# A change to a kernel

A Trainium2 kernel in raw Bass. Each change is traced through the code before it is run; then its result is given, and at the end why.

## The inputs

The reference program's inputs, by name, type and shape:

~~~text
x: float32 [64, 128, 256]
ctx_1024: float32 [64, 128, 256]
L0_xattn_igate_w: float32 [4, 768]
L0_xattn_igate_b: float32 [4]
L0_xattn_fgate_w: float32 [4, 768]
L0_xattn_fgate_b: float32 [4]
L0_xattn_out_w: float32 [256]
L0_ffn_weight: float32 [256, 256]
L1_xattn_Wq: float32 [256, 256]
L1_xattn_Wkv: float32 [256, 512]
L1_ffn_w_gate: float32 [1024, 256]
L1_ffn_w_up: float32 [1024, 256]
L1_ffn_w_down: float32 [256, 1024]
~~~

## The kernel

This version passes the check below. Parts that the changes do not touch are left out, as marked.

~~~python
from contextlib import ExitStack
import concourse.bass as bass
from concourse import mybir
P = 128
B = 64
E = 256
NH = 4
DH = E // NH
EC = E // P
GB = 4
NG = B // GB
INNER = 1024
IC = INNER // P
AUG = DH + 1
VG = E + 2 * NH + NH
BANKS = 8
LN_EPS = 1e-5
NORM_EPS = 1e-8
Q_EPS = 1e-5
ROUND = 12582912.0
ALU = mybir.AluOpType
ACT = mybir.ActivationFunctionType
AX = mybir.AxisListType
# ... lines 24 to 26 left out
AHEAD = {"TQ", "TT", "VG", "GA", "MB"}
def uses(*stages):
    per = {"TT": 2, "GA": 1, "MB": 1}
    return [(s, i) for s in stages for i in range(per.get(s, GB))]
STAGES = ("QK", "DX", "TQ", "U", "TT", "T1", "F0", "VG", "T2", "SC", "GA", "WT", "MB", "O")
FIRST = uses(*[s for s in STAGES if s in AHEAD])
BODY = uses(*STAGES)
LAST = uses(*[s for s in STAGES if s not in AHEAD])
ROUNDS = len(BODY) // BANKS
assert len(BODY) % BANKS == 0 and len(FIRST) <= 2 * BANKS
class Banks:
    def __init__(self, order, start, before):
        count = [sum(1 for i in range(start) if i % BANKS == k) for k in range(BANKS)]
        self.at = {}
        for i, use in enumerate(order):
            k = (start + i) % BANKS
            count[k] += 1
            self.at[use] = (k, count[k] + before)
    def __call__(self, stage, i=0):
        return self.at[(stage, i)]
def build(nc, x, ctx_in, ig_w, ig_b, fg_w, fg_b, out_w, w0, wq, wkv, w_gate, w_up, w_down, out):
    with ExitStack() as ctx:
        def sb(name, shape, dt=F32):
            return ctx.enter_context(nc.sbuf_tensor(name, shape, dt))
        def sem(name):
            return ctx.enter_context(nc.semaphore(name))
        ps = [ctx.enter_context(nc.psum_tensor(f"bank{k}", [P, 512], F32)) for k in range(BANKS)]
# ... lines 54 to 56 left out
        before = sb("before", [P, P])
# ... lines 58 to 62 left out
        magic = sb("magic", [P, 1])
        WX = sb("WX", [P, EC, VG])
        WGQ = sb("WGQ", [P, EC, 2 * NH])
        gate_bias = sb("gate_bias", [P, 2 * NH])
        GT = sb("GT", [P, EC, E])
        W0T = sb("W0T", [P, EC, E], F16)
        WGU = sb("WGU", [P, EC, 2, INNER], BF16)
        WD = sb("WD", [P, IC, E], BF16)
        head_scale = sb("head_scale", [P, E])
        mean_abs = sb("mean_abs", [P, 4])
# ... lines 73 to 82 left out
        xg = sb("xg", [P, 2, GB, E])
        cg = sb("cg", [P, 2, GB, E])
# ... lines 85 to 105 left out
        D = sb("D", [P, GB, NH, P])
        C = sb("C", [P, GB, NH, P])
# ... lines 108 to 168 left out
        am_ready = sem("am_ready")
        sstep = sem("sstep")
        spl_ready = sem("spl_ready")
        m_ready = sem("m_ready")
        thr_ready = sem("thr_ready")
        maxed = sem("maxed")
        exped = sem("exped")
        inved = sem("inved")
        FB = 4
        fx = xg
        fst = sb("fst", [P, FB, 6])
        fmv = sb("fmv", [P, FB, 2])
        fve = sb("fve", [P, FB])
        frs = sb("frs", [P, FB])
        fn = qn
        famax = sb("famax", [P, FB])
        fainv = sb("fainv", [P, FB])
        fscale = sb("fscale", [P, FB])
        fs127 = sb("fs127", [P, FB])
        fback = sb("fback", [P, 2, FB, 2])
        fr = hh
        fq = sb("fq", [P, 2, FB, E], BF16)
        fqT = sb("fqT", [P, 2, EC, P], BF16)
        fsil = D[:, :, :, :].rearrange("p b h s -> p (b h s)").rearrange("p (i k n) -> p i k n", i=2, k=2)
        fh = raw[:, :, :].rearrange("p r n -> p (r n)").rearrange("p (i n) -> p i n", i=2)
        fhr = wtmp[:, :, :].rearrange("p r n -> p (r n)").rearrange("p (i n) -> p i n", i=2)
        fhq = sb("fhq", [P, 2, INNER], BF16)
        fhT = sb("fhT", [P, 2, INNER], BF16)
        hmax = sb("hmax", [P, FB])
        hinv = sb("hinv", [P, FB])
        hscale = sb("hscale", [P, FB])
        hback = sb("hback", [P, FB])
        fo = [x3, x1]
        f_in = [sem(f"f_in{p}") for p in range(2)]
        f_out = sem("f_out")
        f_st = sem("f_st")
        f_mv = sem("f_mv")
        f_ve = sem("f_ve")
        f_rs = sem("f_rs")
        f_n = sem("f_n")
        f_am = sem("f_am")
        f_sc = sem("f_sc")
        f_r = sem("f_r")
        f_q = sem("f_q")
        f_sil = sem("f_sil")
        f_g = sem("f_g")
        f_h = sem("f_h")
        f_hm = sem("f_hm")
        f_hs = sem("f_hs")
        f_hr = sem("f_hr")
        f_hq = sem("f_hq")
        fsc1 = sem("fsc1")
        fsc2 = sem("fsc2")
# ... lines 222 to 224 left out
        held = {"dve": sem("held_dve"), "pool": sem("held_pool")}
        def hold(name, eng, semaphore, value):
            eng.wait_ge(semaphore, value)
            eng.sem_inc(held[name], 1)
        block = ctx.enter_context(nc.Block())
        def grp(t, g):
            return t[bass.ds(g * GB, GB), :, :].rearrange("b s e -> s b e")
        def schedule(eng, turn):
            first = Banks(FIRST, 0, 0)
            turn(first, None, 0, 0)
            with eng.Fori(0, NG // 2 - 1) as j:
                for p in range(2):
                    g = 2 * j + p
                    turn(Banks(BODY, len(FIRST), g * ROUNDS), g, g + 1, p)
            turn(Banks(BODY, len(FIRST), (NG - 2) * ROUNDS), NG - 2, NG - 1, 0)
            turn(Banks(LAST, len(FIRST), (NG - 1) * ROUNDS), NG - 1, None, 1)
        def feed_forward(eng, turn):
            turn(0, 0, True, False)
            with eng.Fori(0, NG // 2 - 1) as j:
                for p in range(2):
                    turn(2 * j + p + 1, 1 - p, False, False)
            turn(NG - 1, 1, False, True)
        @block.sync
        def _(sp):
            sp.dma_start(grow[0:NH, :], ig_w).then_inc(wload[0], 16)
            sp.dma_start(grow[NH:2 * NH, :], fg_w).then_inc(wload[0], 16)
            sp.dma_start(brow[:, 0:NH], ig_b.rearrange("(o n) -> o n", o=1)).then_inc(wload[0], 16)
            sp.dma_start(brow[:, NH:], fg_b.rearrange("(o n) -> o n", o=1)).then_inc(wload[0], 16)
            sp.dma_start(orow[:, :], out_w.rearrange("(o n) -> o n", o=1)).then_inc(wload[0], 16)
            sp.dma_start(WX[:, :, 0:E], wkv[:, E:].rearrange("(c p) n -> p c n", p=P)).then_inc(wload[0], 16)
            sp.dma_start(raw[:, 0:2, :], wq.rearrange("(c p) n -> p c n", p=P)).then_inc(wload[1], 16)
            sp.dma_start(raw[:, 2:4, :], wkv[:, 0:E].rearrange("(c p) n -> p c n", p=P)).then_inc(wload[1], 16)
            sp.dma_start(raw[:, 4:6, :], w0.rearrange("(c p) n -> p c n", p=P)).then_inc(wload[2], 16)
            sp.dma_start(xg[:, 0, :, :], grp(x, 0)).then_inc(x_in[0], 16)
            sp.dma_start(cg[:, 0, :, :], grp(ctx_in, 0)).then_inc(c_in[0], 16)
            sp.wait_ge(wpe, 4)
            sp.wait_ge(tern, 1)
            sp.dma_start(raw[:, :, :], w_gate.rearrange("(c p) n -> p c n", p=P)).then_inc(wload[3], 16)
            sp.wait_ge(tern, 2)
            sp.dma_start(raw[:, :, :], w_up.rearrange("(c p) n -> p c n", p=P)).then_inc(wload[4], 16)
            sp.wait_ge(tern, 3)
            sp.dma_start(raw[:, :, :].rearrange("p (c k) n -> p c (k n)", c=2),
                         w_down.rearrange("(c p) n -> p c n", p=P)).then_inc(wload[5], 16)
            def load(g, p):
                if True:
                    sp.wait_ge(x3_ready, GB * g - GB)
                sp.dma_start(xg[:, p, :, :], grp(x, g)).then_inc(x_in[p], 16)
                sp.dma_start(cg[:, p, :, :], grp(ctx_in, g)).then_inc(c_in[p], 16)
            def store(g):
                sp.wait_ge(x3_ready, GB * g + GB)
                sp.dma_start(grp(out, g), x3[:, :, :]).then_inc(x_out, 16)
            sp.dma_start(xg[:, 1, :, :], grp(x, 1)).then_inc(x_in[1], 16)
            sp.dma_start(cg[:, 1, :, :], grp(ctx_in, 1)).then_inc(c_in[1], 16)
            with sp.Fori(0, NG // 2 - 1) as j:
                for p in range(2):
                    g = 2 * j + p
                    sp.wait_ge(x3_ready, GB * g + GB)
                    sp.dma_start(grp(out, g), x3[:, :, :]).then_inc(x_out, 16)
                    sp.dma_start(xg[:, p, :, :], grp(x, g + 2)).then_inc(x_in[p], 16)
                    sp.dma_start(cg[:, p, :, :], grp(ctx_in, g + 2)).then_inc(c_in[p], 16)
            store(NG - 2)
            store(NG - 1)
            sp.wait_ge(x_out, 16 * NG)
            for g in range(2):
                sp.dma_start(fx[:, g, :, :], grp(out, g)).then_inc(f_in[g], 16)
            def turn(g, p, more):
                sp.wait_ge(fclear[7], FB * g + FB + 1)
                sp.dma_start(grp(out, g), fo[p][:, :, :]).then_inc(f_out, 16)
                if more:
                    sp.dma_start(fx[:, p, :, :], grp(out, g + 2)).then_inc(f_in[p], 16)
            turn(0, 0, True)
            with sp.Fori(0, NG // 2 - 2) as j:
                for p in range(2):
                    turn(2 * j + p + 1, 1 - p, True)
            turn(NG - 3, 1, True)
            turn(NG - 2, 0, False)
            turn(NG - 1, 1, False)
            sp.wait_ge(f_out, 16 * NG)
        @block.tensor
        def _(pe):
            pe.wait_ge(consts, 1)
            pe.wait_ge(wprep, 1)
            for c in range(EC):
                pe.transpose(ps[0][:, 8 * c:8 * c + 8], grow[:, c * P:(c + 1) * P], ident[0:8, 0:8])
                mm = pe.transpose(ps[0][:, 16 + 8 * c:24 + 8 * c], gsum[:, c * P:(c + 1) * P], ident[0:8, 0:8])
            mm.then_inc(wpe, 1)
            pe.matmul(ps[1][:, 0:8], ones[0:1, :], brow[:, :], start=True, stop=True)
            pe.matmul(ps[1][:, 128:128 + E], ones[0:1, :], orow[:, :], start=True, stop=True).then_inc(wpe, 1)
            pe.wait_ge(wload[1], 32)
            for w in range(2):
                for r in range(EC):
                    for c in range(EC):
                        mm = pe.transpose(ps[2 + w][:, c * E + r * P:c * E + (r + 1) * P],
                                          raw[:, 2 * w + r, c * P:(c + 1) * P], ident[:, :])
                mm.then_inc(wpe, 1)
            pe.wait_ge(wcopy, 4)
            for f in range(EC):
                for c in range(EC):
                    mm = pe.matmul(ps[4][:, f * E:(f + 1) * E], wtmp[:, 2 + c, f * P:(f + 1) * P],
                                   wtmp[:, c, :], start=(c == 0), stop=(c == EC - 1))
            mm.then_inc(wpe, 1)
            def ternary(n, rows, cols):
                pe.wait_ge(wprep, 2 + n)
                pe.matmul(ps[5][:, n:n + 1], ones[:, :], part_abs[:, n:n + 1],
                          start=True, stop=True).then_inc(wpe, 1)
                pe.wait_ge(tern, n + 1)
                pb = [ps[6][:, :].bitcast(BF16), ps[7][:, :].bitcast(BF16)]
# ... lines 332 to 345 left out
            pe.wait_ge(ready, 3)
            def turn(bank, g, n, par):
                q = (1 - par) if g is not None else 0
                def open_(stage, i=0):
                    k, value = bank(stage, i)
                    pe.wait_ge(clear[k], value)
                    return ps[k]
                def shut(mm, stage, i=0):
                    mm.then_inc(full[bank(stage, i)[0]], 1)
                def moved(stage, i=0):
                    k, value = bank(stage, i)
                    pe.wait_ge(clear[k], value + 1)
# ... lines 358 to 477 left out
            psh = [ps[k][:, :].bitcast(BF16) for k in range(BANKS)]
            def quant_t(i, s, p):
                pe.wait_ge(f_q, i + 1)
                pe.wait_ge(fclear[bTq], i + 1)
                for c in range(EC):
                    mm = pe.transpose(psh[bTq][:, c * P:(c + 1) * P], fq[:, p, s % FB, c * P:(c + 1) * P], ident_h[:, :])
                mm.then_inc(ffull[bTq], 1)
            def gate_up(i, s):
                pe.wait_ge(fclear[bTq], i + 2)
                for half in range(2):
                    for which, k in ((0, bG[half]), (1, bU[half])):
                        pe.wait_ge(fclear[k], i + 1)
                        for c in range(EC):
                            mm = pe.matmul(ps[k][:, :], fqT[:, s % 2, c, :],
                                           WGU[:, c, which, half * 512:(half + 1) * 512],
                                           start=(c == 0), stop=(c == EC - 1))
                        mm.then_inc(ffull[k], 1)
            def down(i, s):
                pe.wait_ge(f_hq, i + 1)
                for half in range(2):
                    k = bH[half]
                    pe.wait_ge(fclear[k], i + 1)
                    for c in range(4):
                        cc = 4 * half + c
                        mm = pe.transpose(psh[k][:, c * P:(c + 1) * P], fhq[:, s % 2, cc * P:(cc + 1) * P], ident_h[:, :])
                    mm.then_inc(ffull[k], 1)
                pe.wait_ge(fclear[bO], i + 1)
                for cc in range(IC):
                    if cc % 4 == 0:
                        pe.wait_ge(fclear[bH[cc // 4]], i + 2)
                    mm = pe.matmul(ps[bO][:, 0:E], fhT[:, s % 2, cc * P:(cc + 1) * P], WD[:, cc, :],
                                   start=(cc == 0), stop=(cc == IC - 1))
                mm.then_inc(ffull[bO], 1)
            quant_t(0, 0, 0)
            def ffn_turn(g, p, first, last):
                for s in range(FB):
                    i = FB * g + s
                    gate_up(i, s)
                    if s < FB - 1:
                        quant_t(i + 1, s + 1, p)
                    elif not last:
                        quant_t(i + 1, 0, 1 - p)
                    if s or not first:
                        down(i - 1, s + 3)
            feed_forward(pe, ffn_turn)
            down(B - 1, 3)
        @block.scalar
        def _(act):
            act.wait_ge(wpe, 1)
            for c in range(EC):
                act.activation(WGQ[:, c, :], ps[0][:, 8 * c:8 * c + 8], ACT.Copy, scale=8.0)
                a = act.activation(WX[:, c, E:E + 8], ps[0][:, 16 + 8 * c:24 + 8 * c], ACT.Copy)
            a.then_inc(wcopy, 1)
            act.wait_ge(wpe, 2)
            act.activation(gate_bias[:, :], ps[1][:, 0:8], ACT.Copy)
            act.activation(head_scale[:, :], ps[1][:, 128:128 + E], ACT.Copy, bias=1.0).then_inc(wcopy, 1)
            for w in range(2):
                act.wait_ge(wpe, 3 + w)
                act.activation(wtmp[:, 2 * w:2 * w + 2, :], ps[2 + w][:, :].rearrange("p (c n) -> p c n", c=2),
                               ACT.Copy).then_inc(wcopy, 1)
            act.wait_ge(wpe, 5)
            act.activation(GT[:, :, :], ps[4][:, :].rearrange("p (c n) -> p c n", c=2), ACT.Copy,
                           scale=1.0 / 16.0).then_inc(wcopy, 1)
            pb = [ps[6][:, :].bitcast(BF16), ps[7][:, :].bitcast(BF16)]
            pe_count = 5
            for n, cols in enumerate((2, 2, 2, 8)):
                pe_count += 1
                for c in range(cols):
                    pe_count += 1
                    act.wait_ge(wpe, pe_count)
                    dst = (W0T[:, c, :] if n == 0 else WGU[:, c, n - 1, :] if n < 3 else WD[:, c, :])
                    act.activation(dst, pb[c % 2][:, 0:(E if n in (0, 3) else INNER)], ACT.Copy).then_inc(wcopy, 1)
            act.wait_ge(wcopy, 19)
            act.sem_inc(ready, 1)
            def turn(bank, g, n, par):
                q = (1 - par) if g is not None else 0
                def filled(stage, i=0):
                    k, value = bank(stage, i)
                    act.wait_ge(full[k], value)
                    return ps[k], clear[k]
                for stage in STAGES:
# ... lines 559 to 597 left out
                    if stage == "T2":
                        for b in range(GB):
                            o, done = filled("T2", b)
                            act.activation(x2T[:, b, :], o[:, 0:E], ACT.Copy).then_inc(done, 1)
                        if n is not None:
                            act.wait_ge(gstep, 4 * n + 3)
                            act.activation(gexp[:, :, :], gabs[:, :, :], ACT.Exp, scale=-1.0).then_inc(g_exp, 1)
                            act.wait_ge(g_exp, n + 1)
                            act.activation(glog[:, :, :], gexp[:, :, :], ACT.Ln, bias=1.0).then_inc(g_log, 1)
                    if stage == "VG" and g is None:
                        act.wait_ge(gstep, 4 * n + 3)
                        act.activation(gexp[:, :, :], gabs[:, :, :], ACT.Exp, scale=-1.0).then_inc(g_exp, 1)
                        act.wait_ge(g_exp, n + 1)
                        act.activation(glog[:, :, :], gexp[:, :, :], ACT.Ln, bias=1.0).then_inc(g_log, 1)
                    if stage == "SC":
                        for b in range(GB):
                            o, done = filled("SC", b)
                            act.wait_ge(maxed, GB * g + b + 1)
                            act.activation(ew[:, b, :], o[:, 0:P], ACT.Exp, bias=negmax[:, b:b + 1],
                                           accum_out=esum[:, b:b + 1]).then_inc(done, 1)
            schedule(act, turn)
            act.sem_inc(phase1, 1)
            act.wait_ge(phase1, 2)
            def fin(k, i):
                act.wait_ge(ffull[k], i + 1)
            def ffn_a(i, s, p):
                fin(0, i)
                act.activation(fqT[:, s % 2, :, :], ps[0][:, :].bitcast(BF16)[:, 0:E].rearrange("p (c t) -> p c t", c=EC),
                               ACT.Copy).then_inc(fclear[0], 1)
                for half in range(2):
                    k = 1 + 2 * half
                    fin(k, i)
                    act.activation(fsil[:, s % 2, half, :], ps[k][:, :], ACT.Silu,
                                   scale=fback[:, p, s % FB, 0:1]).then_inc(fclear[k], 1)
            def ffn_b(i, s):
                act.wait_ge(f_hs, i + 1)
                act.activation(fhr[:, s % 2, :], fh[:, s % 2, :], ACT.Identity, scale=hscale[:, s % FB:s % FB + 1],
                               bias=magic[:, 0:1]).then_inc(f_hr, 1)
                for half in range(2):
                    k = 5 + half
                    fin(k, i)
                    act.activation(fhT[:, s % 2, half * 512:(half + 1) * 512], ps[k][:, :].bitcast(BF16)[:, 0:512],
                                   ACT.Copy).then_inc(fclear[k], 1)
            def ffn_turn(g, p, first, last):
                for s in range(FB):
                    ffn_a(FB * g + s, s, p)
                    if s or not first:
                        ffn_b(FB * g + s - 1, s + 3)
            feed_forward(act, ffn_turn)
            ffn_b(B - 1, 3)
        @block.gpsimd
        def _(pool):
            pool.memset(ident[:, :], 0.0)
            pool.memset(below[:, :], -1.0)
            pool.memset(ident_h[:, :], 0.0)
            pool.memset(upto[:, :], 1.0)
            pool.memset(before[:, :], 1.0)
            pool.memset(minus_half[:, :], -0.5)
            pool.memset(magic[:, :], ROUND)
            pool.memset(ones[:, :], 1.0)
            pool.memset(pick[:, :, :], 0.0)
# ... lines 659 to 663 left out
            for c in range(EC):
                last = pool.memset(WX[:, c, E + 2 * NH:VG], 0.0)
            last.then_inc(sel0, 1)
            pool.wait_ge(sel0, 1)
            pool.memset(below[0:32, 0:1], 0.0)
            pool.memset(below[0:64, 1:2], 0.0).then_inc(sel0, 1)
            pool.wait_ge(sel0, 2)
            for c in range(EC):
                for k in range(2):
                    last = pool.memset(WX[k * DH:(k + 1) * DH, c, E + 2 * NH + 2 * c + k:E + 2 * NH + 2 * c + k + 1],
                                       1.0 / DH)
            last.then_inc(sel0, 1)
            pool.wait_ge(sel0, 3)
            n = 3
# ... lines 678 to 692 left out
            def power(i, group):
                pool.wait_ge(veps[i], group + 1)
                pool.tensor_tensor(rs[i][:, :], ve[i][:, :], minus_half[:, 0:GB], ALU.pow).then_inc(rstd[i], 1)
            def turn(bank, g, n, par):
                q = (1 - par) if g is not None else 0
                if n is not None:
                    power(0, n)
                if g is not None:
                    for b in range(GB):
                        k, value = bank("DX", b)
                        hold("pool", pool, clear[k], value + 1)
                        pool.affine_select(out=D[:, b, :, :], in_=D[:, b, :, :], compare_op=ALU.is_ge, fill=0.0,
                                           base=0, pattern=[[0, NH], [1, P]],
                                           channel_multiplier=-1).then_inc(d_cut, 1)
                    pool.wait_ge(h_var, g + 1)
                    pool.tensor_tensor(hr[:, :], hv[:, :], minus_half[:, :], ALU.pow).then_inc(h_rstd, 1)
                    power(1, g)
                if n is not None:
                    for b in range(GB):
                        k, value = bank("VG", b)
                        pool.wait_ge(clear[k], value + 1)
                        mean = vg[q][:, b, E + 2 * NH:VG].unsqueeze(2).broadcast_to([P, NH, DH])
                        pool.tensor_tensor(vaug[q][:, b, :, 0:DH], cg[:, q, b, :].rearrange("p (h d) -> p h d", h=NH),
                                           mean, ALU.subtract).then_inc(vaug_ready, 1)
                if g is not None:
                    power(2, g)
                if n is not None:
                    hold("pool", pool, am_ready, n + 1)
                    pool.tensor_copy(hi_b[:, :, :], am[:, :, :]).then_inc(sstep, 1)
                    source, part, rest = am, hi_b, r1
                    for k in range(2):
                        hold("pool", pool, sstep, 6 * n + 3 * k + 1)
                        pool.tensor_scalar(rest[:, :, :], part[:, :, :], below[0:96, k:k + 1], None,
                                           ALU.mult).then_inc(sstep, 1)
                        pool.wait_ge(sstep, 6 * n + 3 * k + 2)
                        pool.tensor_tensor(rest[:, :, :], rest[:, :, :], source[:, :, :], ALU.add).then_inc(sstep, 1)
                        hold("pool", pool, sstep, 6 * n + 3 * k + 3)
                        if k == 0:
                            pool.tensor_copy(mid_b[:, :, :], r1[:, :, :]).then_inc(sstep, 1)
                            source, part, rest = r1, mid_b, r2
                    pool.tensor_copy(spl[q][:, :, :], r2[:, :, :]).then_inc(spl_ready, 1)
            schedule(pool, turn)
            def ffn_pow(g):
                pool.wait_ge(f_ve, g + 1)
                pool.tensor_tensor(frs[:, :], fve[:, :], minus_half[:, 0:FB], ALU.pow).then_inc(f_rs, 1)
            def ffn_round(i, s):
                hold("pool", pool, f_hr, i + 1)
                pool.tensor_scalar(fhq[:, s % 2, :], fhr[:, s % 2, :], ROUND, None, ALU.subtract).then_inc(f_hq, 1)
            ffn_pow(0)
            def ffn_turn(g, p, first, last):
                for s in range(FB):
                    if s or not first:
                        ffn_round(FB * g + s - 1, s + 3)
                    if s == 0 and not last:
                        ffn_pow(g + 1)
            feed_forward(pool, ffn_turn)
            ffn_round(B - 1, 3)
        @block.vector
        def _(dve):
            dve.wait_ge(wload[0], 96)
            dve.tensor_tensor(gsum[:, :], grow[:, E:2 * E], grow[:, 2 * E:3 * E], ALU.add).then_inc(wprep, 1)
            chain = [0]
            def link(ins):
                chain[0] += 1
                ins.then_inc(hstep, 1)
                dve.wait_ge(hstep, chain[0])
            pe_count = 5
            for n, (rows, count) in enumerate(((2, E * E), (8, INNER * E), (8, INNER * E), (8, INNER * E))):
                off = 4 if n == 0 else 0
                w = raw[:, off:off + rows, :]
# ... lines 763 to 768 left out
                dve.tensor_reduce(part_abs[:, n:n + 1], w, AX.XY, ALU.add,
                                  apply_absolute_value=True).then_inc(wprep, 1)
                pe_count += 1
                dve.wait_ge(wpe, pe_count)
                link(dve.tensor_scalar(mean_abs[:, n:n + 1], ps[5][:, n:n + 1], 1.0 / count, Q_EPS, ALU.mult, ALU.max))
                link(dve.reciprocal(mean_inv[:, n:n + 1], mean_abs[:, n:n + 1]))
                link(dve.tensor_scalar(t, w, mean_inv[:, n:n + 1], ROUND, ALU.mult, ALU.add))
                link(dve.tensor_scalar(t, t, ROUND, 1.0, ALU.subtract, ALU.min))
# ... lines 777 to 784 left out
            def statistics(i, src, group):
                for b in range(GB):
                    dve.bn_stats(st[i][:, b, :], src[:, b, :]).then_inc(stats[i], 1)
                hold("dve", dve, stats[i], GB * group + GB)
                for b in range(GB):
                    dve.bn_aggr(mv[i][:, b, :], st[i][:, b, :]).then_inc(aggr[i], 1)
                dve.wait_ge(aggr[i], GB * group + GB)
                dve.tensor_scalar(ve[i][:, :], mv[i][:, :, 1], LN_EPS, 64.0 if i == 0 else 1.0,
                                  ALU.add, ALU.mult).then_inc(veps[i], 1)
            def normalise(i, dst, src, group, done):
                dve.wait_ge(rstd[i], group + 1)
                for b in range(GB):
                    dve.tensor_scalar(dst[:, b, :], src[:, b, :], mv[i][:, b, 0:1], rs[i][:, b:b + 1],
                                      ALU.subtract, ALU.mult).then_inc(done, 1)
            def turn(bank, g, n, par):
                q = (1 - par) if g is not None else 0
                def filled(stage, i=0):
                    k, value = bank(stage, i)
                    dve.wait_ge(full[k], value)
                    return ps[k], clear[k]
# ... lines 805 to 808 left out
                if g is not None:
# ... lines 810 to 852 left out
                    for b in range(GB):
                        k, value = bank("T1", b)
                        dve.wait_ge(hi_ready, GB * g + b + 1)
                        dve.tensor_tensor(nlo[:, b, :], ps[k][:, 0:E], nhi[:, b, :],
                                          ALU.subtract).then_inc(clear[k], 1)
                    for b in range(GB):
                        o, done = filled("F0", b)
# ... lines 860 to 865 left out
                if n is not None:
# ... lines 867 to 876 left out
                    dve.tensor_copy(igr[:, :, 0:16].rearrange("p k (b h) -> p k b h", b=GB),
                                    gates[:, :, 0:NH].unsqueeze(1).broadcast_to(rep)).then_inc(g_ready, 1)
                    dve.tensor_scalar(gneg[:, :, :], gneg[:, :, :], 0.0, None, ALU.max).then_inc(gstep, 1)
                    dve.wait_ge(gstep, 4 * n + 4)
                    dve.wait_ge(g_log, n + 1)
                    dve.tensor_tensor(nlf[:, :, 0:16].rearrange("p k (b h) -> p k b h", b=GB),
                                      gneg[:, :, :].unsqueeze(1).broadcast_to(rep),
                                      glog[:, :, :].unsqueeze(1).broadcast_to(rep), ALU.add).then_inc(g_ready, 1)
                if g is not None:
                    for b in range(GB):
                        k, value = bank("SC", b)
                        dve.wait_ge(full[k], value)
                        dve.tensor_reduce(negmax[:, b:b + 1], ps[k][:, 0:P], AX.X, ALU.max,
                                          negate=True).then_inc(maxed, 1)
                if n is not None:
                    k, value = bank("GA")
# ... lines 893 to 895 left out
                    dve.wait_ge(am_ready, n + 1)
                    dve.tensor_tensor(mT[:, :], ncs[0:16, :], am[0:16, 1, :], ALU.subtract).then_inc(m_ready, 1)
                if g is not None:
                    for b in range(GB):
                        o, done = filled("WT", b)
                        dve.tensor_copy(ewT[:, b, :], o[:, 0:P]).then_inc(done, 1)
                    dve.reciprocal(einv[:, :], esum[:, :]).then_inc(inved, 1)
                    dve.wait_ge(inved, g + 1)
                    if not isinstance(g, int) or g > 0:
                        dve.wait_ge(x_out, 16 * g)
                    for b in range(GB):
                        o, done = filled("O", b)
                        dve.scalar_tensor_tensor(out=x3[:, b, :], in0=o[:, 0:E], scalar=einv[:, b:b + 1],
                                                 in1=x2[:, b, :], op0=ALU.mult, op1=ALU.add).then_inc(done, 1)
                    k, value = bank("O", GB - 1)
                    dve.wait_ge(clear[k], value + 1)
                    dve.sem_inc(x3_ready, GB)
            schedule(dve, turn)
            dve.sem_inc(phase1, 1)
            def ffn_norm(g, p, step):
                if step == 0:
                    dve.wait_ge(f_in[p], 8 * (g - p) + 16)
                    for b in range(FB):
                        dve.bn_stats(fst[:, b, :], fx[:, p, b, :]).then_inc(f_st, 1)
                    hold("dve", dve, f_st, GB * g + GB)
                    for b in range(FB):
                        dve.bn_aggr(fmv[:, b, :], fst[:, b, :]).then_inc(f_mv, 1)
                    dve.wait_ge(f_mv, GB * g + GB)
                    dve.tensor_scalar(fve[:, :], fmv[:, :, 1], LN_EPS, None, ALU.add).then_inc(f_ve, 1)
                if step == 1:
                    dve.wait_ge(f_rs, g + 1)
                    for b in range(FB):
                        dve.tensor_scalar(fn[:, b, :], fx[:, p, b, :], fmv[:, b, 0:1], frs[:, b:b + 1],
                                          ALU.subtract, ALU.mult).then_inc(f_n, 1)
                    dve.wait_ge(f_n, GB * g + GB)
                    dve.tensor_reduce(famax[:, :], fn[:, :, :], AX.X, ALU.max,
                                      apply_absolute_value=True).then_inc(f_am, 1)
                if step == 2:
                    dve.wait_ge(f_am, g + 1)
                    dve.tensor_scalar(fscale[:, :], famax[:, :], Q_EPS, None, ALU.max).then_inc(f_sc, 1)
                    dve.wait_ge(f_sc, 3 * g + 1)
                    dve.reciprocal(fainv[:, :], fscale[:, :]).then_inc(f_sc, 1)
                    dve.tensor_scalar(fback[:, p, :, 0], fscale[:, :], mean_abs[:, 1:2], 1.0 / 127.0,
                                      ALU.mult, ALU.mult)
                    dve.tensor_scalar(fback[:, p, :, 1], fscale[:, :], mean_abs[:, 2:3], 1.0 / 127.0,
                                      ALU.mult, ALU.mult).then_inc(fsc1, 1)
                    dve.wait_ge(f_sc, 3 * g + 2)
                    dve.tensor_scalar(fs127[:, :], fainv[:, :], 127.0, None, ALU.mult).then_inc(f_sc, 1)
                    dve.wait_ge(f_sc, 3 * g + 3)
                    for b in range(FB):
                        dve.tensor_scalar(fr[:, b, :], fn[:, b, :], fs127[:, b:b + 1], ROUND,
                                          ALU.mult, ALU.add).then_inc(f_r, 1)
                    dve.wait_ge(fsc1, g + 1)
                    for b in range(FB):
                        dve.wait_ge(f_r, GB * g + b + 1)
                        dve.tensor_scalar(fq[:, p, b, :], fr[:, b, :], ROUND, None, ALU.subtract).then_inc(f_q, 1)
            def ffn_mul(i, s, p):
                for half in range(2):
                    k = 2 + 2 * half
                    dve.wait_ge(ffull[k], i + 1)
                    dve.wait_ge(fclear[k - 1], i + 2)
                    ins = dve.scalar_tensor_tensor(out=fh[:, s % 2, half * 512:(half + 1) * 512], in0=ps[k][:, :],
                                             scalar=fback[:, p, s % FB, 1:2], in1=fsil[:, s % 2, half, :],
                                             op0=ALU.mult, op1=ALU.mult)
                    ins.then_inc(fclear[k], 1)
                dve.wait_ge(fclear[4], i + 2)
                dve.tensor_reduce(hmax[:, s % FB:s % FB + 1], fh[:, s % 2, :], AX.X, ALU.max,
                                  apply_absolute_value=True).then_inc(f_hm, 1)
                dve.wait_ge(f_hm, i + 1)
                dve.tensor_scalar(hback[:, s % FB:s % FB + 1], hmax[:, s % FB:s % FB + 1], Q_EPS, None,
                                  ALU.max).then_inc(fsc2, 1)
                dve.wait_ge(fsc2, 3 * i + 1)
                dve.reciprocal(hinv[:, s % FB:s % FB + 1], hback[:, s % FB:s % FB + 1]).then_inc(fsc2, 1)
                dve.wait_ge(fsc2, 3 * i + 2)
                dve.tensor_scalar(hscale[:, s % FB:s % FB + 1], hinv[:, s % FB:s % FB + 1], 127.0, None,
                                  ALU.mult).then_inc(f_hs, 1)
                dve.tensor_scalar(hmax[:, s % FB:s % FB + 1], hback[:, s % FB:s % FB + 1], down_scale[:, 0:1], None,
                                  ALU.mult).then_inc(fsc2, 1)
            def ffn_out(i, s, g, p):
                if s % FB == 0 and (not isinstance(g, int) or g > 1):
                    dve.wait_ge(f_out, 16 * g - 16)
                dve.wait_ge(ffull[7], i + 1)
                dve.wait_ge(fsc2, 3 * i + 3)
                dve.scalar_tensor_tensor(out=fo[p][:, s % FB, :], in0=ps[7][:, 0:E],
                                         scalar=hmax[:, s % FB:s % FB + 1], in1=fx[:, p, s % FB, :],
                                         op0=ALU.mult, op1=ALU.add).then_inc(fclear[7], 1)
            for step in range(3):
                ffn_norm(0, 0, step)
            def ffn_turn(g, p, first, last):
                for s in range(FB):
                    i = FB * g + s
                    ffn_mul(i, s, p)
                    if s:
                        ffn_out(i - 1, s - 1, g, p)
                    elif not first:
                        ffn_out(i - 1, FB - 1, g - 1, 1 - p)
                    if s < 3 and not last:
                        ffn_norm(g + 1, 1 - p, s)
            feed_forward(dve, ffn_turn)
            ffn_out(B - 1, 3, NG - 1, 1)
_INS = ['x', 'ctx_1024', 'L0_xattn_igate_w', 'L0_xattn_igate_b', 'L0_xattn_fgate_w', 'L0_xattn_fgate_b',
        'L0_xattn_out_w', 'L0_ffn_weight', 'L1_xattn_Wq', 'L1_xattn_Wkv', 'L1_ffn_w_gate', 'L1_ffn_w_up',
        'L1_ffn_w_down']
_OUTS = [((64, 128, 256), 'float32')]
def kernel(**inputs):
    import numpy as _np
    import concourse.bacc as _bacc
    from concourse import mybir as _mybir
    from concourse.bass_utils import run_bass_kernel_spmd as _run
    nc = _bacc.Bacc("TRN2", target_bir_lowering=False, num_devices=1)
    arrays, args = {}, []
    for name in _INS:
        a = _np.ascontiguousarray(inputs[name])
        arrays[f"in_{name}_dram"] = a
        args.append(nc.dram_tensor(f"in_{name}_dram", a.shape, _mybir.dt.from_np(a.dtype), kind="ExternalInput").ap())
    for i, (shape, dtype) in enumerate(_OUTS):
        dt = _mybir.dt.from_np(_np.dtype(dtype))
        args.append(nc.dram_tensor(f"out_{i}_dram", shape, dt, kind="ExternalOutput").ap())
# ... lines 1014 to 1017 left out
~~~

## The check

Each version is built for the chip and then run in the instruction-level simulator with its race detector on. The run must end, and the outputs must be finite and agree with the reference within bounds. A version can fail by a data race, a semaphore race, a deadlock, NaN or inf, wrong values, a read of memory that it has not written, or a refusal by the build. The simulator fills memory that was never written with NaN and refuses most reads of bytes that still belong to an earlier tile. The race detector takes semaphore waits and drains, with what follows from them, as order. Queue order serves between TensorE's matmuls and transposes, except in the row-tile case below; on another engine it does not order a compute instruction's write after an earlier compute instruction's read, whatever the distance. It also counts as data races, when nothing orders them, two engines on one PSUM bank and 32-partition quadrant, reads included; two matmuls from different row tiles of one tiling mode into one bank and quadrant; and two Pool instructions in which different Q7 cores both read or both write the same 16 partitions, the cores being counted from each operand's start partition. A wait on an engine's compute instruction covers its earlier compute instructions. Most reads of SBUF or PSUM bytes last written under another tensor's name are refused, padding included.

## Change 1, to the kernel above

~~~diff
--- before.py
+++ after.py
@@ -175,7 +175,7 @@
         exped = sem("exped")
         inved = sem("inved")
         FB = 4
-        fx = xg
+        fx = [xg[:, 0, :, :], xg[:, 1, :, :], cg[:, 0, :, :], cg[:, 1, :, :]]
         fst = sb("fst", [P, FB, 6])
         fmv = sb("fmv", [P, FB, 2])
         fve = sb("fve", [P, FB])
@@ -199,8 +199,8 @@
         hscale = sb("hscale", [P, FB])
         hback = sb("hback", [P, FB])
         fo = [x3, x1]
-        f_in = [sem(f"f_in{p}") for p in range(2)]
-        f_out = sem("f_out")
+        f_in = [sem(f"f_in{p}") for p in range(4)]
+        f_out = [sem(f"f_out{p}") for p in range(2)]
         f_st = sem("f_st")
         f_mv = sem("f_mv")
         f_ve = sem("f_ve")
@@ -240,10 +240,11 @@
             turn(Banks(LAST, len(FIRST), (NG - 1) * ROUNDS), NG - 1, None, 1)
         def feed_forward(eng, turn):
             turn(0, 0, True, False)
-            with eng.Fori(0, NG // 2 - 1) as j:
-                for p in range(2):
-                    turn(2 * j + p + 1, 1 - p, False, False)
-            turn(NG - 1, 1, False, True)
+            with eng.Fori(0, NG // 4 - 1) as j:
+                for p in range(4):
+                    turn(4 * j + p + 1, (p + 1) % 4, False, False)
+            for g in range(NG - 3, NG):
+                turn(g, g % 4, False, g == NG - 1)
         @block.sync
         def _(sp):
             sp.dma_start(grow[0:NH, :], ig_w).then_inc(wload[0], 16)
@@ -285,21 +286,17 @@
             store(NG - 2)
             store(NG - 1)
             sp.wait_ge(x_out, 16 * NG)
-            for g in range(2):
-                sp.dma_start(fx[:, g, :, :], grp(out, g)).then_inc(f_in[g], 16)
-            def turn(g, p, more):
+            for g in range(4):
+                sp.dma_start(fx[g], grp(out, g)).then_inc(f_in[g], 16)
+            def turn(g, p, first, last):
+                if not first and not (isinstance(g, int) and g + 3 >= NG):
+                    q = (p + 3) % 4
+                    sp.dma_start(fx[q], grp(out, g + 3)).then_inc(f_in[q], 16)
                 sp.wait_ge(fclear[7], FB * g + FB + 1)
-                sp.dma_start(grp(out, g), fo[p][:, :, :]).then_inc(f_out, 16)
-                if more:
-                    sp.dma_start(fx[:, p, :, :], grp(out, g + 2)).then_inc(f_in[p], 16)
-            turn(0, 0, True)
-            with sp.Fori(0, NG // 2 - 2) as j:
-                for p in range(2):
-                    turn(2 * j + p + 1, 1 - p, True)
-            turn(NG - 3, 1, True)
-            turn(NG - 2, 0, False)
-            turn(NG - 1, 1, False)
-            sp.wait_ge(f_out, 16 * NG)
+                sp.dma_start(grp(out, g), fo[p % 2][:, :, :]).then_inc(f_out[p % 2], 16)
+            feed_forward(sp, turn)
+            for p in range(2):
+                sp.wait_ge(f_out[p], 8 * NG)
         @block.tensor
         def _(pe):
             pe.wait_ge(consts, 1)
@@ -514,12 +511,13 @@
                     i = FB * g + s
                     gate_up(i, s)
                     if s < FB - 1:
-                        quant_t(i + 1, s + 1, p)
+                        quant_t(i + 1, s + 1, p % 2)
                     elif not last:
-                        quant_t(i + 1, 0, 1 - p)
-                    if s or not first:
-                        down(i - 1, s + 3)
+                        quant_t(i + 1, 0, 1 - p % 2)
+                    if s > 1 or not first:
+                        down(i - 2, s + 2)
             feed_forward(pe, ffn_turn)
+            down(B - 2, 2)
             down(B - 1, 3)
         @block.scalar
         def _(act):
@@ -618,33 +616,43 @@
             schedule(act, turn)
             act.sem_inc(phase1, 1)
             act.wait_ge(phase1, 2)
-            def fin(k, i):
+            def filled2(k, i):
                 act.wait_ge(ffull[k], i + 1)
-            def ffn_a(i, s, p):
-                fin(0, i)
+            def quantised_t(i, s):
+                filled2(0, i)
                 act.activation(fqT[:, s % 2, :, :], ps[0][:, :].bitcast(BF16)[:, 0:E].rearrange("p (c t) -> p c t", c=EC),
                                ACT.Copy).then_inc(fclear[0], 1)
+            def silu(i, s, p):
                 for half in range(2):
                     k = 1 + 2 * half
-                    fin(k, i)
+                    filled2(k, i)
                     act.activation(fsil[:, s % 2, half, :], ps[k][:, :], ACT.Silu,
                                    scale=fback[:, p, s % FB, 0:1]).then_inc(fclear[k], 1)
-            def ffn_b(i, s):
+            def scale_product(i, s):
                 act.wait_ge(f_hs, i + 1)
                 act.activation(fhr[:, s % 2, :], fh[:, s % 2, :], ACT.Identity, scale=hscale[:, s % FB:s % FB + 1],
                                bias=magic[:, 0:1]).then_inc(f_hr, 1)
+            def product_t(i, s):
                 for half in range(2):
                     k = 5 + half
-                    fin(k, i)
+                    filled2(k, i)
                     act.activation(fhT[:, s % 2, half * 512:(half + 1) * 512], ps[k][:, :].bitcast(BF16)[:, 0:512],
                                    ACT.Copy).then_inc(fclear[k], 1)
+            quantised_t(0, 0)
             def ffn_turn(g, p, first, last):
                 for s in range(FB):
-                    ffn_a(FB * g + s, s, p)
+                    i = FB * g + s
+                    silu(i, s, p % 2)
                     if s or not first:
-                        ffn_b(FB * g + s - 1, s + 3)
+                        scale_product(i - 1, s + 3)
+                    if s < FB - 1 or not last:
+                        quantised_t(i + 1, s + 1)
+                    if s > 1 or not first:
+                        product_t(i - 2, s + 2)
             feed_forward(act, ffn_turn)
-            ffn_b(B - 1, 3)
+            scale_product(B - 1, 3)
+            product_t(B - 2, 2)
+            product_t(B - 1, 3)
         @block.gpsimd
         def _(pool):
             pool.memset(ident[:, :], 0.0)
@@ -736,15 +744,24 @@
                 pool.wait_ge(f_ve, g + 1)
                 pool.tensor_tensor(frs[:, :], fve[:, :], minus_half[:, 0:FB], ALU.pow).then_inc(f_rs, 1)
             def ffn_round(i, s):
-                hold("pool", pool, f_hr, i + 1)
-                pool.tensor_scalar(fhq[:, s % 2, :], fhr[:, s % 2, :], ROUND, None, ALU.subtract).then_inc(f_hq, 1)
+                pool.wait_ge(f_hr, i + 1)
+                pool.tensor_tensor(fhq[:, s % 2, :], fhr[:, s % 2, :], magic[:, 0:1].broadcast_to([P, INNER]),
+                                   ALU.subtract).then_inc(f_hq, 1)
+            def ffn_round_x(g, p):
+                for b in range(FB):
+                    pool.wait_ge(f_r, FB * g + b + 1)
+                    pool.tensor_tensor(fq[:, p, b, :], fr[:, b, :], magic[:, 0:1].broadcast_to([P, E]),
+                                       ALU.subtract).then_inc(f_q, 1)
             ffn_pow(0)
+            ffn_round_x(0, 0)
             def ffn_turn(g, p, first, last):
                 for s in range(FB):
                     if s or not first:
                         ffn_round(FB * g + s - 1, s + 3)
                     if s == 0 and not last:
                         ffn_pow(g + 1)
+                    if s == 3 and not last:
+                        ffn_round_x(g + 1, 1 - p % 2)
             feed_forward(pool, ffn_turn)
             ffn_round(B - 1, 3)
         @block.vector
@@ -914,9 +931,9 @@
             dve.sem_inc(phase1, 1)
             def ffn_norm(g, p, step):
                 if step == 0:
-                    dve.wait_ge(f_in[p], 8 * (g - p) + 16)
+                    dve.wait_ge(f_in[p], 4 * (g - p) + 16)
                     for b in range(FB):
-                        dve.bn_stats(fst[:, b, :], fx[:, p, b, :]).then_inc(f_st, 1)
+                        dve.bn_stats(fst[:, b, :], fx[p][:, b, :]).then_inc(f_st, 1)
                     hold("dve", dve, f_st, GB * g + GB)
                     for b in range(FB):
                         dve.bn_aggr(fmv[:, b, :], fst[:, b, :]).then_inc(f_mv, 1)
@@ -925,7 +942,7 @@
                 if step == 1:
                     dve.wait_ge(f_rs, g + 1)
                     for b in range(FB):
-                        dve.tensor_scalar(fn[:, b, :], fx[:, p, b, :], fmv[:, b, 0:1], frs[:, b:b + 1],
+                        dve.tensor_scalar(fn[:, b, :], fx[p][:, b, :], fmv[:, b, 0:1], frs[:, b:b + 1],
                                           ALU.subtract, ALU.mult).then_inc(f_n, 1)
                     dve.wait_ge(f_n, GB * g + GB)
                     dve.tensor_reduce(famax[:, :], fn[:, :, :], AX.X, ALU.max,
@@ -935,9 +952,9 @@
                     dve.tensor_scalar(fscale[:, :], famax[:, :], Q_EPS, None, ALU.max).then_inc(f_sc, 1)
                     dve.wait_ge(f_sc, 3 * g + 1)
                     dve.reciprocal(fainv[:, :], fscale[:, :]).then_inc(f_sc, 1)
-                    dve.tensor_scalar(fback[:, p, :, 0], fscale[:, :], mean_abs[:, 1:2], 1.0 / 127.0,
+                    dve.tensor_scalar(fback[:, p % 2, :, 0], fscale[:, :], mean_abs[:, 1:2], 1.0 / 127.0,
                                       ALU.mult, ALU.mult)
-                    dve.tensor_scalar(fback[:, p, :, 1], fscale[:, :], mean_abs[:, 2:3], 1.0 / 127.0,
+                    dve.tensor_scalar(fback[:, p % 2, :, 1], fscale[:, :], mean_abs[:, 2:3], 1.0 / 127.0,
                                       ALU.mult, ALU.mult).then_inc(fsc1, 1)
                     dve.wait_ge(f_sc, 3 * g + 2)
                     dve.tensor_scalar(fs127[:, :], fainv[:, :], 127.0, None, ALU.mult).then_inc(f_sc, 1)
@@ -946,9 +963,6 @@
                         dve.tensor_scalar(fr[:, b, :], fn[:, b, :], fs127[:, b:b + 1], ROUND,
                                           ALU.mult, ALU.add).then_inc(f_r, 1)
                     dve.wait_ge(fsc1, g + 1)
-                    for b in range(FB):
-                        dve.wait_ge(f_r, GB * g + b + 1)
-                        dve.tensor_scalar(fq[:, p, b, :], fr[:, b, :], ROUND, None, ALU.subtract).then_inc(f_q, 1)
             def ffn_mul(i, s, p):
                 for half in range(2):
                     k = 2 + 2 * half
@@ -973,26 +987,27 @@
                                   ALU.mult).then_inc(fsc2, 1)
             def ffn_out(i, s, g, p):
                 if s % FB == 0 and (not isinstance(g, int) or g > 1):
-                    dve.wait_ge(f_out, 16 * g - 16)
+                    dve.wait_ge(f_out[p % 2], 8 * (g - p % 2))
                 dve.wait_ge(ffull[7], i + 1)
                 dve.wait_ge(fsc2, 3 * i + 3)
-                dve.scalar_tensor_tensor(out=fo[p][:, s % FB, :], in0=ps[7][:, 0:E],
-                                         scalar=hmax[:, s % FB:s % FB + 1], in1=fx[:, p, s % FB, :],
+                dve.scalar_tensor_tensor(out=fo[p % 2][:, s % FB, :], in0=ps[7][:, 0:E],
+                                         scalar=hmax[:, s % FB:s % FB + 1], in1=fx[p][:, s % FB, :],
                                          op0=ALU.mult, op1=ALU.add).then_inc(fclear[7], 1)
             for step in range(3):
                 ffn_norm(0, 0, step)
             def ffn_turn(g, p, first, last):
                 for s in range(FB):
                     i = FB * g + s
-                    ffn_mul(i, s, p)
-                    if s:
-                        ffn_out(i - 1, s - 1, g, p)
+                    ffn_mul(i, s, p % 2)
+                    if s > 1:
+                        ffn_out(i - 2, s - 2, g, p)
                     elif not first:
-                        ffn_out(i - 1, FB - 1, g - 1, 1 - p)
+                        ffn_out(i - 2, s + 2, g - 1, (p - 1) % 4)
                     if s < 3 and not last:
-                        ffn_norm(g + 1, 1 - p, s)
+                        ffn_norm(g + 1, (p + 1) % 4, s)
             feed_forward(dve, ffn_turn)
-            ffn_out(B - 1, 3, NG - 1, 1)
+            ffn_out(B - 2, 2, NG - 1, 3)
+            ffn_out(B - 1, 3, NG - 1, 3)
 _INS = ['x', 'ctx_1024', 'L0_xattn_igate_w', 'L0_xattn_igate_b', 'L0_xattn_fgate_w', 'L0_xattn_fgate_b',
         'L0_xattn_out_w', 'L0_ffn_weight', 'L1_xattn_Wq', 'L1_xattn_Wkv', 'L1_ffn_w_gate', 'L1_ffn_w_up',
         'L1_ffn_w_down']
~~~

### Trace

1. The hunks in order.
 - `fx`: two slots of xg become four, `xg[:,0]`, `xg[:,1]`, `cg[:,0]`, `cg[:,1]`.
 - `f_in` has 4 semaphores and `f_out` has 2.
 - `feed_forward`: Fori unrolled by 4, then three static turns.
 - SP: four first loads; a turn loads g+3, then stores g.
 - PE: `down` lags by two items; fq parity is `p % 2`.
 - ACT: split into `quantised_t`, `silu`, `scale_product`, `product_t`, in a new order.
 - Pool: `ffn_round` becomes a tensor_tensor with `magic`, with a plain wait; `ffn_round_x` is new and writes fq.
 - DVE norm: new `f_in` value, fback parity, fq block removed.
 - DVE out: `f_out` value, lag of two, two calls in the tail.

2. Loop coverage. NG=16, so Fori runs j=0..2. With p=0..3, g=4j+p+1 gives 1..12 and slots (p+1)%4 = 1,2,3,0. The static turns are 13, 14, 15 with slots 1, 2, 3. Every group is visited once with slot g%4. The tail `ffn_out(B - 1, 3, NG - 1, 3)` uses slot 3, which matches.

3. SP loads. Turn 0 loads nothing. Turn 1 loads group 4 into q=(1+3)%4=0, turn 12 loads group 15 into slot 3, and turns 13 to 15 load nothing. Does the load overwrite an x still being read? Turn 1 follows turn 0's `wait_ge(fclear[7], 5)`, which is outputs 0..3, the last readers of slot 0 (with a first clear of 1, as `fclear[bO] >= i+1` implies). Turn 12 follows the wait of turn 11. Closed.
 In DRAM, group g+3 was written by phase 1 stores that `x_out >= 16*NG` covers. The feed-forward store of group g comes after outputs that read its loaded copy. Closed.

4. `f_in[p]` value `4*(g-p)+16`: g=0 gives 16, g=4 gives 32, g=15 in slot 3 gives 64. Slot 3 receives groups 3, 7, 11, 15, so 64. A slot has one DMA in flight, since the next load follows outputs that waited for the previous one. No mixing of partial increments.

5. `f_out[p % 2]` value `8*(g - p%2)`: g=1 gives 0; g=2 gives 16, store 0; g=3 gives 16, store 1; g=15 gives 112, seven stores of odd groups. The wait stands only at s%4==0, reached in the s=2 branch with the current g and p. The static g=0 skips it. The final value is 8*16=128 on each, eight stores. Store g+2 is issued after outputs that waited for store g, so these do not overlap either.

6. cg as a target: does a phase 1 reader of cg remain? The printed reader is Pool's vaug subtraction, feeding `vaug_ready`; the consumer in the PE turn is in left-out lines. The printed SP loop already reloads `cg[:, p]` on `x3_ready >= GB*g+GB` alone. The last stores need x3_ready for groups 14 and 15, and `x_out` follows them, so both cg slots have the same guard. No unseen reader can be ruled on directly, but each context group feeds its output, and the guard is at its end.
 The first `ffn_out` writes x3, read by store 15. DVE has waited on `f_in[0]`, whose DMA follows the x_out wait. Closed.

7. Lag of two, engine by engine. PE turn i: gate_up(i), quant_t(i+1), down(i-2). ACT turn i: silu(i), scale_product(i-1), quantised_t(i+1), product_t(i-2). Pool: round(i-1). DVE: mul(i), out(i-2), norm step. First trips: down(0) at i=2, with product_t(0) and out(0) at i=2. Last: turn 63 handles 61, then the tails handle 62 and 63 on PE, ACT and DVE; ACT and Pool finish 63. Counts agree.

8. Two-slot buffers under the longer lag.
 - fhq: can round(i) overwrite what down(i-2) reads? It waits f_hr(i), from scale_product(i) in ACT turn i+1. ACT passed `filled2(5/6, i-2)` of product_t(i-2) in turn i, so both halves of the transposes are done. For i=2, product_t(0) is in turn 2. Closed.
 - fhr: scale_product(i) follows the same wait, and those transposes waited `f_hq >= i-1`, so Pool's read of item i-2 ended. Closed.
 - fhT: product_t(i) waits for transposes queued behind the matmuls of down(i-2); the increment covers them.
 - fh: mul(i) waits on silu(i)'s clear, and scale_product(i-2) is earlier on ACT. Closed.
 - fsil: silu(i) waits gate_up(i), behind gate_up(i-1), which waited fclear[2] and [4] >= i, so mul(i-2) has read. Closed.
 - fqT: quantised_t(i+1) waits ffull[0] from quant_t(i+1), behind gate_up(i-1). Closed. The s+1=4 case gives slot 0, which matches item i+1.
 - hmax has four slots: out(i) at turn i+2 precedes mul(i+4), and its DVE waits on f_hm lie between.

9. fr is single, and now Pool reads it. Does DVE's step 2 for group g+1 overwrite fr of group g while Pool reads? Step 2 is in turn g at s=2, after `ffn_out(4g)`, which waits ffull[7] >= 4g+1. That is down(4g), behind quant_t(4g+3) on PE, which waited `f_q >= 4g+4`: all four roundings. For g=0: `s > 1` runs out(0) at s=2, before step 2. It holds, by exactly this order.

10. fq slots: round_x(g+1) writes parity (g+1)%2, last read by quant_t(4g-1). Pool has just waited f_hr(4g+2), thus mul(4g+2), thus gate_up(4g+2), behind that transpose. Closed.

11. Waits that left with the fq block. fback: silu now depends on Pool's f_q, Pool on f_r, and the fr instructions are after the fback writes on DVE, so the wait on f_r covers them. For DVE itself `wait_ge(fsc1, g+1)` stays. Are the last fr reads of fn and fs127 ordered before their next DVE writes? Each mul has `wait_ge(f_hm, i+1)`, a wait on a later DVE instruction, covering the earlier reads. Closed. fback parity: step 2 of g+1 overwrites group g-1, whose silu(4g-1) was waited for in mul(4g-1).

12. Deadlock at a group end, turn i=4g+3. gate_up(4g+3) needs only work of earlier turns. silu(4g+3) runs, scale_product(4g+2) needs mul(4g+2), then Pool rounds 4g+2 and does round_x(g+1), whose f_r came from DVE s=2. quant_t(4g+4) follows, then quantised_t(4g+4), down(4g+1) with product_t(4g+1), then out(4g+1). No edge returns.
 At s=0, ffn_pow(g+1) needs step 0, after out(4g-2), which needs quant_t(4g+1) with fq rounded in the turn before. Step 0 for group 4 needs SP turn 1, after outputs 0..3. No cycle.

13. Pool operands: fr, fhr and magic are in SBUF. magic is fully memset by Pool, and later sel0 waits cover it. Subtracting 12582912 gives integers up to 127, exact in bf16. Replacing hold by wait_ge drops only an increment of `held`, and no printed line waits on it; the existing tensor_tensor powers also use plain waits. All instructions start at partition 0, so Q7 cores match. The first fclear increments and lines 222 to 224 are left out; the diff does not touch them.

14. Weighing. Semaphore counts, slots, parities and tails agree, and no wait cycle was found. The riskiest new access is Pool's read of single-buffered fr against the next DVE write; the `ffull[7]` wait of out(4g) closes it through quant_t(4g+3). A residual risk is unseen cg readers. The forecast is a pass.

Verdict before the run: it passes the check (chance of passing: 88 in 100).

### Result

The version passed the check.

## Why change 1 passed

A near version failed with a semaphore race:

~~~text
SemaphoreRace: DVE (I-5371) waits for semaphore $180 f_out >= 16, which can be met by SP (I-133) (incremented it to 16) and also by SP (I-161) (incremented it to 32): on hardware the wait may pass after either.
~~~

From that version to this one:

~~~diff
--- before.py
+++ after.py
@@ -201,5 +201,5 @@
         fo = [x3, x1]
         f_in = [sem(f"f_in{p}") for p in range(4)]
-        f_out = sem("f_out")
+        f_out = [sem(f"f_out{p}") for p in range(2)]
         f_st = sem("f_st")
         f_mv = sem("f_mv")
@@ -294,7 +294,8 @@
                     sp.dma_start(fx[q], grp(out, g + 3)).then_inc(f_in[q], 16)
                 sp.wait_ge(fclear[7], FB * g + FB + 1)
-                sp.dma_start(grp(out, g), fo[p % 2][:, :, :]).then_inc(f_out, 16)
+                sp.dma_start(grp(out, g), fo[p % 2][:, :, :]).then_inc(f_out[p % 2], 16)
             feed_forward(sp, turn)
-            sp.wait_ge(f_out, 16 * NG)
+            for p in range(2):
+                sp.wait_ge(f_out[p], 8 * NG)
         @block.tensor
         def _(pe):
@@ -987,5 +988,5 @@
             def ffn_out(i, s, g, p):
                 if s % FB == 0 and (not isinstance(g, int) or g > 1):
-                    dve.wait_ge(f_out, 16 * g - 16)
+                    dve.wait_ge(f_out[p % 2], 8 * (g - p % 2))
                 dve.wait_ge(ffull[7], i + 1)
                 dve.wait_ge(fsc2, 3 * i + 3)
~~~

The easiest place to break was the output store semaphore. Both `fo` buffers are reused every second group, so `ffn_out` for group 2 must know that store 0 has finished.

In the near version DVE waited `f_out >= 16` there. SP could already have issued store 1, because its `fclear[7]` wait needs only groups 0 and 1 to be output. The message names both increments, to 16 and to 32. Likely they are stores 0 and 1. The deciding rule comes from the message: a wait must not be satisfiable by an increment that is ordered neither after the wait nor after the increments that the wait counts. The Trainium skill's DMA page gives the chip side: two DMAs in flight on one semaphore can fill the count before the first has landed.

This version uses `f_out[p % 2]` with `8 * (g - p % 2)`. Group 2 waits for 16 on `f_out[0]`. The next increment there is store 2, behind `fclear[7] >= 13`, hence behind outputs 8 to 11, which follow that DVE wait. Store 1 counts on `f_out[1]`. The final waits are 8 × 16 = 128 each, eight stores.

Before change 1, likely protection came from `f_in`: the load of g+2 followed store g on SP, and DVE had waited for that load. Within one ring a later packet's write comes after an earlier packet's read, so there the load's writes come after the store's reads of `fo`; nothing is ordered across DMA engines, so on a chip that protection depends on how the packets of the two DMAs are spread (not run).

The trace in hindsight. Step 5 decided it: one semaphore per parity, with store g+2 issued only after outputs that waited for store g. Its values 16, 112 and 128 recount correctly. Step 13's statement about start partition 0 holds for the new Pool instructions, which is its subject; the setup memsets of `WX` also start at `k * DH`. Step 6 rested on unseen readers of `cg`; the pass leaves no reported race there in the simulator. Step 9's chain through `f_q >= 4g+4` recounts correctly. Lines 222 to 224 stayed unseen.

To carry over. When loads or stores are reordered on a DMA queue, check for every completion wait whether a second DMA on the same semaphore, one that the wait does not count, is ordered neither after that wait nor after the increments that it counts; if so, one cure is to give each in-flight buffer its own semaphore and recount the values.
